# A change to a kernel

A Trainium2 kernel in raw Bass. Each change is traced through the code before it is run; then its result is given, and at the end why.

## The inputs

From the reference program:

~~~python
kernel_name = 'mk_gps_d1_gnn_r8_1ba78e'
~~~

The reference program's inputs, by name, type and shape:

~~~text
x: float32 [1250, 1024]
src: int32 [20000]
dst: int32 [20000]
L0_gnn_W_self0: float32 [1024, 1024]
L0_gnn_W_neigh0: float32 [1024, 1024]
L0_gnn_b0: float32 [1024]
L0_gnn_W_self1: float32 [1024, 1024]
L0_gnn_W_neigh1: float32 [1024, 1024]
L0_gnn_b1: float32 [1024]
L0_mix_Wq: float32 [1024, 1024]
L0_mix_bq: float32 [1024]
L0_mix_Wk: float32 [1024, 1024]
L0_mix_bk: float32 [1024]
L0_mix_Wv: float32 [1024, 1024]
L0_mix_bv: float32 [1024]
L0_mix_Wo: float32 [1024, 1024]
L0_mix_bo: float32 [1024]
L0_ffn_w_gate: float32 [384, 1024]
L0_ffn_w_up: float32 [384, 1024]
L0_ffn_w_down: float32 [1024, 384]
~~~

## The kernel

This version passes the check below. Parts that the changes do not touch are left out, as marked.

~~~python
from contextlib import ExitStack
import concourse.bass as bass
from concourse import mybir
F32 = mybir.dt.float32
F16 = mybir.dt.float16
I32 = mybir.dt.int32
ALU = mybir.AluOpType
ACT = mybir.ActivationFunctionType
AX = mybir.AxisListType
ABSMAX = bass.bass_isa.ReduceOp.max
P = 128
MAGIC = 1.5 * 2.0 ** 23
# ... lines 13 to 19 stand in the diff
    def __call__(self, ins):
# ... lines 21 to 23 left out
def build(nc, x, src, dst, Ws0, Wn0, b0, Ws1, Wn1, b1, Wq, bq, Wk, bk, Wv, bv, Wo, bo, wgate, wup, wdown, out):
    N, D = x.shape
    E = src.shape[0]
    I = wup.shape[0]
    KC = D // P
    NT = 10
    TP = N // NT
    NP = N + 6
    ET, EP = 160, E // 160
    EH = ET // 2
    NB = 4
    EMAX = ET // NB
    IC = I // P
    BLK = 32
    NBLK = D // BLK
    NF = 3 * IC
    HD = D // 2
    NR = 4
# ... lines 42 to 46 left out
    with ctx:
        top = [16512]
        def region(nbytes):
            at = top[0]
            top[0] += -(-nbytes // 32) * 32
            assert top[0] <= 229312, top[0]
            return at
# ... lines 54 to 58 left out
        def sb(name, shape, dt, offset=None):
            if offset is None:
                offset = region(size(shape, dt))
            return nc.alloc_sbuf_tensor_at(name, shape, dt, offset=offset)
        class Area:
            def __init__(self, at, end):
                self.at, self.end = at, end
            def __call__(self, name, shape, dt):
                t = nc.alloc_sbuf_tensor_at(name, shape, dt, offset=self.at)
# ... lines 68 to 74 stand in the diff
        RF = region(NR * 4096)
        RE = region(2 * 16384)
        RG = region(10240)
# ... lines 78 to 95 stand in the diff
        U = sb("U", [P, IC * N], F32, RD)
        G = sb("G", [P, IC * N], F32, RD + 15008)
        xs = sb("xs", [P, 2, D], F32, RE)
# ... lines 99 to 111 stand in the diff
        e_mm = edge("e_mm", [EH, 4], F32)
# ... lines 113 to 129 left out
        const = Area(RZ, 229312)
# ... lines 131 to 149 left out
        sv = const("sv", [P, 24], F32)
# ... lines 151 to 158 left out
        am3 = const("am3", [P, IC], F32)
# ... lines 160 to 162 left out
        s_ug = const("s_ug", [P, NF], F32)
# ... lines 164 to 169 stand in the diff
            return ps[:, b * 512:(b + n) * 512]
# ... lines 171 to 187 stand in the diff
        dve_step, act_step, pool_step = sem("dve_step"), sem("act_step"), sem("pool_step")
# ... lines 189 to 197 left out
        w_hi, raw_done = sem("w_hi"), sem("raw_done")
        xn_done = sem("xn_done")
        xn_free = [sem("xn_free0"), sem("xn_free1")]
        q_min, q_exp, k_min, k_exp = sem("q_min"), sem("q_exp"), sem("k_min"), sem("k_exp")
        v_ready, v_hi, v_lo = sem("v_ready"), sem("v_hi"), sem("v_lo")
        all_max, all_done = sem("all_max"), sem("all_done")
        h_hi, so_ok = sem("h_hi"), sem("so_ok")
        mm_done, mm_free, p_hi = sem("mm_done"), sem("mm_free"), sem("p_hi")
# ... lines 206 to 212 stand in the diff
        v2_ok, std2_ok, ln2_ok, xs2_ok, xt2_done, xt2_free = (
# ... lines 214 to 218 left out
        gate_ok, sig_ok, o_code, o_hi, o_lo = (sem(n) for n in ("gate_ok", "sig_ok", "o_code", "o_hi", "o_lo"))
# ... lines 220 to 226 stand in the diff
            items += [("product", 4 * g + i) for i in range(4)]
# ... lines 228 to 241 left out
        def turned_to(t):
            return bank(6 if t % 2 == 0 else 3, 2)
# ... lines 244 to 299 stand in the diff
            if j < IC:
# ... lines 301 to 309 stand in the diff
            return slice(c * N, (c + 1) * N)
        def rows(t):
            return slice(t * TP, (t + 1) * TP)
        block = ctx.enter_context(nc.Block())
        @block.sync
        def _(sp):
            for q, (a, h) in enumerate(((src, 0), (src, 1), (dst, 0), (dst, 1))):
# ... lines 317 to 323 stand in the diff
                kind, *of = ring[r]
                slot = raw[:, r % NR, :]
                if kind == "chunk":
                    g, i = of
                    view = XW[i].rearrange("(k p) n -> p k n", p=P)[:, :, bass.ts(g, P)]
                    sp.dma_start(slot.rearrange("p (k n) -> p k n", k=KC), view).then_inc(raw_in[r % NR], 16)
                elif kind == "max":
                    w, k = of
                    sp.dma_start(slot, MW[w][k * P:(k + 1) * P, :]).then_inc(raw_in[r % NR], 16)
                elif kind == "half":
                    w, h, j = of
                    view = MW[w].rearrange("(k p) n -> p k n", p=P)[:, 2 * j:2 * j + 2, h * HD:(h + 1) * HD]
                    sp.dma_start(slot.rearrange("p (k n) -> p k n", k=2), view).then_inc(raw_in[r % NR], 16)
                else:
                    sp.dma_start(slot.rearrange("p (k n) -> p k n", k=KC), ffn_chunk(of[0])).then_inc(
                        raw_in[r % NR], 16)
            for r in range(NR):
                load(r)
# ... lines 342 to 439 stand in the diff
            steps(pool.memset(ident32[:, :], 0.0))
# ... lines 441 to 466 left out
            def ffn_max(j):
                pool.wait_ge(fw_max, j + 1)
                pool.partition_all_reduce(ag_fw[:, j:j + 1], am_fw[:, j:j + 1], P, ABSMAX).then_inc(fw_all, 1)
            for g in range(KC):
# ... lines 471 to 489 stand in the diff
            steps = Steps(act, act_step)
            def counts(u):
                act.wait_ge(ab_done, u + 1)
                if u == 0:
                    act.wait_ge(pads_set, 1)
                act.activation(AT[:TP, :, rows(WINDOWS[u])],
# ... lines 496 to 502 stand in the diff
                steps(act.activation(xs[:TP, 0, :], x_all[:TP, t, :], ACT.Square, bias=ln[:TP, 3, t:t + 1],
# ... lines 504 to 506 left out
            act.activation(ln[:TP, 1, :], sq[:TP, :], ACT.Copy, scale=1.0 / D).then_inc(squares_ok, 1)
# ... lines 508 to 512 left out
            def xn_tile(t):
                if t >= 2:
                    act.wait_ge(xt_done, t - 1)
                act.activation(xs[:TP, t % 2, :], x_all[:TP, t, :], ACT.Identity, bias=ln[:TP, 3, t:t + 1],
                               scale=ln[:TP, 0, t:t + 1]).then_inc(xs_ok, 1)
            def turned_hi(t):
                act.wait_ge(xt_done, t + 1)
                act.activation(xnT[:, :, 0, rows(t)], turned_to(t).rearrange("p (k n) -> p k n", n=P)[:, :, 0:TP],
                               ACT.Copy).then_inc(xt_hi, 1)
# ... lines 522 to 528 stand in the diff
                        xn_tile(t + 2)
            def chunk_hi(g, i):
                c = 4 * g + i
                if i == 0:
# ... lines 533 to 539 stand in the diff
                n = half_index(w, part)
# ... lines 541 to 547 stand in the diff
                        k = 2 * j + q
                        last = act.activation(hb[:, n % 2, k, 0, :], raw[:, r % NR, q * HD:(q + 1) * HD], ACT.Copy,
                                              scale=so[:, k:k + 1])
# ... lines 551 to 562 left out
            def job(entry):
                kind, *of = entry
                if kind == "half":
                    act.wait_ge(so_ok, of[0] + 1)
                    half_hi(*of)
                elif kind == "ffn":
                    ffn_hi(*of)
# ... lines 570 to 582 left out
            for g in range(KC):
# ... lines 584 to 594 left out
                act.activation(T[:, 0, :], acc_of("product", 4 * g + 1)[:, 0:N], ACT.Identity,
                               bias=bias[:, BK, g:g + 1], scale=inv[:, par, 1:2]).then_inc(xn_free[1], 1)
                act.wait_ge(k_min, g + 1)
                act.activation(T[:, 1, :], T[:, 1, :], ACT.Exp).then_inc(k_exp, 1)
                if g + 1 < KC:
                    chunk_hi(g + 1, 1)
# ... lines 601 to 607 stand in the diff
                    counts(EARLY + g)
                if g + 1 < KC:
# ... lines 610 to 644 stand in the diff
# ... lines 645 to 708 left out
        def _(pe):
# ... lines 710 to 740 left out
            def turn_xn(t):
                pe.wait_ge(xs_ok, t + 1)
                if t >= 2:
                    pe.wait_ge(xt_free, t - 1)
                for k in range(KC):
                    mm = pe.transpose(turned_to(t)[:, k * P:k * P + TP], xs[:TP, t % 2, k * P:(k + 1) * P],
                                      ident32[:TP, :TP])
                mm.then_inc(xt_done, 1)
            for u in range(EARLY):
                if u >= 2:
                    pe.wait_ge(ab_free, u - 1 if u <= ALONE + 1 else u)
                window(u)
                if u >= ALONE:
                    turn_xn(2 * (u - ALONE))
# ... lines 755 to 763 stand in the diff
                            mm = pe.matmul(acc_of("product", c)[:, a:b], whl[:, i, wp, k, :], xnT[:, k, ap, a:b],
                                           start=(k == 0 and wp == 0 and ap == 0), stop=(k == KC - 1 and wp == 1))
                mm.then_inc(xn_done, 1)
# ... lines 767 to 802 left out
            def half_product(n, stationary):
                w, part = HALVES[n]
                for t in range(NT):
                    i = 10 * n + t
# ... lines 807 to 813 stand in the diff
                        pe.wait_ge(mm_free, i - 5)
                    for k in range(KC):
                        if t == 0 and k % 2 == 0:
                            pe.wait_ge(raw_done, at["half", w, part, k // 2] + 1)
                        for ap, wp in ((0, 0), (0, 1), (1, 0)):
                            mm = pe.matmul(bank(i % 6), stationary[:, k, ap, t * TP:t * TP + P],
                                           hb[:, n % 2, k, wp, :], start=(k == 0 and wp == 0 and ap == 0),
                                           stop=(k == KC - 1 and ap == 1))
# ... lines 822 to 843 stand in the diff
            half_product(6, hT)
# ... lines 845 to 855 left out
            for t in range(NT):
                if t < 3:
                    pe.wait_ge(mm_free, 80)
                else:
                    pe.wait_ge(ag1_free, t - 2)
                for s in range(NT):
# ... lines 862 to 868 stand in the diff
# ... lines 869 to 871 left out
            for n, (m, r) in enumerate(UG):
                lo, hi = FCOLS[r]
                pe.wait_ge(c_lo, r + 1)
# ... lines 875 to 889 stand in the diff
                    wide = P if b == N or (t + 1) * TP < b else TP
                    for c in range(2):
# ... lines 892 to 894 left out
# ... lines 895 to 901 stand in the diff
        @block.vector
        def _(dve):
# ... lines 904 to 941 left out
            def pow2(to, of, tmp):
# ... lines 943 to 945 left out
# ... lines 946 to 952 stand in the diff
                if g == 0:
                    dve.wait_ge(bias_in, 64)
# ... lines 955 to 967 left out
# ... lines 968 to 974 stand in the diff
# ... lines 975 to 1078 left out
            def ffn_split(j):
# ... lines 1080 to 1097 left out
                dve.scalar_tensor_tensor(fw16[:, 1, :, :].rearrange("p k n -> p (k n)"), flat,
                                         sv[:, S_FW:S_FW + 1], fw16[:, 0, :, :].rearrange("p k n -> p (k n)"),
# ... lines 1100 to 1106 stand in the diff
                kind, *of = entry
                if kind == "max":
                    weight_max(*of)
                elif kind == "half":
                    if of[0] not in scaled:
                        scaled.add(of[0])
                        weight_scale(of[0])
                    half_lo(*of)
                else:
                    ffn_split(*of)
            dve.memset(VT[:, :, :, N:NP], 0.0)
            for g in range(KC):
# ... lines 1119 to 1121 left out
                if g + 1 < KC:
                    prepare_max(g + 1)
# ... lines 1124 to 1131 stand in the diff
                    dve.wait_ge(deg_free, 2)
# ... lines 1133 to 1139 stand in the diff
                    chunk_lo(g + 1, 2)
                v_low(g)
                if ("window", EARLY + g) in items:
# ... lines 1143 to 1151 stand in the diff
                                           ALU.mult, ALU.add))
# ... lines 1153 to 1156 left out
            steps(dve.reciprocal(sv[:, TMP:TMP + 1], sw[:, WN0:WN0 + 1]))
# ... lines 1158 to 1173 stand in the diff
                                         ALU.subtract).then_inc(hl_ok, 1)
            for g in range(KC):
# ... lines 1176 to 1178 left out
                dve.tensor_tensor(Tg[:, g % 2, :], acc(g % 2)[:, 0:N], dinvb[:, :], ALU.mult).then_inc(ag_free[g % 2], 1)
                dve.wait_ge(ag_free[g % 2], g // 2 + 1)
# ... lines 1181 to 1242 stand in the diff
                for h in range(2):
# ... lines 1244 to 1356 left out
def kernel(**inputs):
# ... lines 1358 to 1363 left out
    for name in _INS:
        a = _np.ascontiguousarray(inputs[name])
        arrays[f"in_{name}_dram"] = a
        args.append(nc.dram_tensor(f"in_{name}_dram", a.shape, _mybir.dt.from_np(a.dtype), kind="ExternalInput").ap())
    for i, (shape, dtype) in enumerate(_OUTS):
        dt = _mybir.dt.from_np(_np.dtype(dtype))
        args.append(nc.dram_tensor(f"out_{i}_dram", shape, dt, kind="ExternalOutput").ap())
# ... lines 1371 to 1374 left out
~~~

## The check

Each version is built for the chip and then run in the instruction-level simulator with its race detector on. The run must end, and the outputs must be finite and agree with the reference within bounds. A version can fail by a data race, a semaphore race, a deadlock, NaN or inf, wrong values, a read of memory that it has not written, or a refusal by the build. The simulator fills memory that was never written with NaN and refuses most reads of bytes that still belong to an earlier tile. The race detector takes semaphore waits and drains, with what follows from them, as order. Queue order serves between TensorE's matmuls and transposes, except in the row-tile case below; on another engine it does not order a compute instruction's write after an earlier compute instruction's read, whatever the distance. It also counts as data races, when nothing orders them, two engines on one PSUM bank and 32-partition quadrant, reads included; two matmuls from different row tiles of one tiling mode into one bank and quadrant; and two Pool instructions in which different Q7 cores both read or both write the same 16 partitions, the cores being counted from each operand's start partition. A wait on an engine's compute instruction covers its earlier compute instructions. Most reads of SBUF or PSUM bytes last written under another tensor's name are refused, padding included.

## Change 1, to the kernel above

~~~diff
--- before.py
+++ after.py
@@ -13,7 +13,7 @@
 XSCALE = 1024.0
 S_H, MAX_WS, S_FW, Q_X, Q_U, Q_G, Q_GS, Q_O, S_DN, TMP, TMP2, DFAC, INV_O, INV_S = (
     0, 1, 2, 4, 6, 8, 10, 12, 14, 16, 18, 20, 21, 22)
-WN0, WO_, WN1, WS1, X2, MG, MGS, MU, MO = range(9)
+WO_, WN0, WN1, WS1, X2, MG, MGS, MU, MO = range(9)
 class Steps:
     def __init__(self, eng, sem):
         self.eng, self.sem, self.k = eng, sem, 0
@@ -68,7 +68,7 @@
                 self.at += -(-size(shape, dt) // 64) * 64
                 assert self.at <= self.end, (name, self.at - self.end)
                 return t
-        RA = region(40960)
+        RA = region(40192)
         RB = region(40960)
         RC = region(40960)
         RD = region(NT * NP * 2)
@@ -78,18 +78,18 @@
         RZ = top[0]
         xnT = sb("xnT", [P, KC, 2, NP], F16, RA)
         hT = sb("hT", [P, KC, 2, NP], F16, RA)
-        x_acc = sb("x_acc", [P, NT, D], F32, RA)
+        x2nT = sb("x2nT", [P, KC, N], F32, RA)
+        Sg = sb("Sg", [P, IC * N], F32, RA)
+        o16 = sb("o16", [P, IC, 2, NP], F16, RA + 15040)
         x_all = sb("x_all", [P, NT, D], F32, RB)
         VT = sb("VT", [P, KC, 2, NP], F16, RB)
-        P16b = sb("P16b", [P, NT, 2, D], F16, RB)
+        P16 = sb("P16", [P, NT, 2, D], F16, RB)
         codeT = sb("codeT", [P, KC, 2, N], F16, RB)
         whl = sb("whl", [P, 4, 2, KC, P], F16, RC)
         T = sb("T", [P, 2, N], F32, RC + 16384)
         Qs = sb("Qs", [P, N], F32, RC + 26400)
         S_a = sb("S_a", [P, N], F32, RC + 31424)
-        P16a = sb("P16a", [P, NT, 2, D], F16, RC)
-        w9 = sb("w9", [P, NF, 2, D], F16, RC)
-        fw16 = sb("fw16", [P, 2, KC, P], F16, RC + NF * 4096)
+        x_acc = sb("x_acc", [P, NT, D], F32, RC)
         AT = sb("AT", [P, NT, NP], F16, RD)
         raw = sb("raw", [P, NR, D], F32, RF)
         xs2 = sb("xs2", [P, 2, D], F32, RF)
@@ -99,13 +99,14 @@
         hb = sb("hb", [P, 2, KC, 2, HD], F16, RE)
         Tg = sb("Tg", [P, 2, N], F32, RE + 16384)
         S_c = sb("S_c", [P, N], F32, RE + 16384 + 10016)
-        x2nT = sb("x2nT", [P, KC, N], F32, RE)
-        Sg = sb("Sg", [P, IC * N], F32, RE)
-        o16 = sb("o16", [P, IC, 2, NP], F16, RE + 15040)
+        w8 = sb("w8", [P, NF - 1, 2, D], F16, RE)
         dinvb = sb("dinvb", [P, N], F32, RG)
         S_b = sb("S_b", [P, N], F32, RG + 5024)
-        bias_b = sb("bias_b", [P, 2, HD], F32, RG)
-        xt = sb("xt", [P, 3, HD], F32, RG + 4096)
+        bo_b = sb("bo_b", [P, D], F32, RG + 5024)
+        fw16 = sb("fw16", [P, 2, KC, P], F16, RG)
+        wst = sb("wst", [P, 2, D], F16, RG + 4096)
+        b1_hi = sb("b1_hi", [P, HD], F32, RG + 8192)
+        w_last = sb("w_last", [P, 2, D], F16, RG)
         edge = Area(RC + 16384, RC + 36480)
         e_int = edge("e_int", [EH, 4, EP], I32)
         e_f = edge("e_f", [EH, 4, EP], F32)
@@ -164,6 +165,7 @@
         dcol = const("dcol", [P, NT], F32)
         stats2 = const("stats2", [P, 2, 6], F32)
         amax2 = const("amax2", [P, 2, NT], F32)
+        b1_lo = const("b1_lo", [P, HD], F32)
         ps = ctx.enter_context(nc.psum_tensor("ps", [P, 4096], F32))
         ps16 = ps[:, :].bitcast(F16)
         def bank(b, n=1):
@@ -171,17 +173,17 @@
         def acc(par):
             return ps[:, par * 1536:par * 1536 + 1536]
         s_scr = nc.dram_tensor("s_scratch", (D, N), F32, kind="Internal").ap()
-        xm = nc.dram_tensor("xm_scratch", (N, D), F32, kind="Internal").ap()
+        w_scr = nc.dram_tensor("w_scratch", (NF, P, 2 * D), F16, kind="Internal").ap()
         def sem(name):
             return ctx.enter_context(nc.semaphore(name))
-        edges_in, bias_in, bb_in = sem("edges_in"), sem("bias_in"), sem("bb_in")
+        edges_in, bias_in, bo_in, b1_in = sem("edges_in"), sem("bias_in"), sem("bo_in"), sem("b1_in")
         x_in = [sem(f"x_in{i}") for i in range(NT)]
         raw_in = [sem(f"raw_in{i}") for i in range(NR)]
         s_out = [sem("s_out0"), sem("s_out1")]
         s_in = [sem("s_in0"), sem("s_in1")]
-        xt_in = [sem(f"xt_in{i}") for i in range(3)]
-        xt_out = [sem(f"xt_out{i}") for i in range(3)]
         xacc_in = [sem(f"xacc_in{i}") for i in range(NT)]
+        wst_out = sem("wst_out")
+        w9_in = [sem(f"w9_in{i}") for i in range(NF)]
         out_done = sem("out_done")
         ident_set, pool_set, iota_set = sem("ident_set"), sem("pool_set"), sem("iota_set")
         pads_set = sem("pads_set")
@@ -206,7 +208,7 @@
         ag_done = sem("ag_done")
         ag_free = [sem("ag_free0"), sem("ag_free1")]
         t_ok, hh_ok, hl_ok = sem("t_ok"), sem("hh_ok"), sem("hl_ok")
-        xt_b, m1_ok, gelu_ok = sem("xt_b"), sem("m1_ok"), sem("gelu_ok")
+        b1_ok, m1_ok, gelu_ok = sem("b1_ok"), sem("m1_ok"), sem("gelu_ok")
         fw_max, fw_all, fw_s, fw_hi, fwt_done, fwt_free = (
             sem(n) for n in ("fw_max", "fw_all", "fw_s", "fw_hi", "fwt_done", "fwt_free"))
         ag1_done, ag1_free = sem("ag1_done"), sem("ag1_free")
@@ -220,7 +222,7 @@
         dn_done, dn_free = sem("dn_done"), sem("dn_free")
         WINDOWS = [NT - 1 - u for u in range(NT)]
         ALONE = 3
-        EARLY = ALONE + NT // 2
+        EARLY = ALONE + NT // 2 - 1
         DEG_G = NT - EARLY
         items = []
         for g in range(KC):
@@ -244,56 +246,44 @@
         XW = (Wq, Wk, Wv, Ws0)
         MW = {WN0: Wn0, WO_: Wo, WN1: Wn1, WS1: Ws1}
         BQ, BK, BV, B0 = range(4)
-        ring = [("chunk", c // 4, c % 4) for c in range(4 * KC)]
-        at = {}
+        ring, at = [], {}
         def enter(*entry):
             at[entry] = len(ring)
             ring.append(entry)
-        for k in range(KC):
-            enter("max", WN0, k)
+        for i in range(4):
+            enter("chunk", 0, i)
+        for g in range(1, KC):
+            for i in range(4):
+                enter("chunk", g, i)
+            enter("max", WO_, g - 1)
+        enter("max", WO_, KC - 1)
         for h in range(2):
             for j in range(4):
-                enter("half", WN0, h, j)
+                enter("half", WO_, h, j)
+        jobs = {}
+        def behind(n, t, *entry):
+            enter(*entry)
+            jobs.setdefault((n, t), []).append(entry)
         for k in range(KC):
-            enter("max", WO_, k)
+            behind(0, k, "max", WN0, k)
         for j in range(4):
-            enter("half", WO_, 0, j)
+            behind(1, 2 * j, "half", WN0, 0, j)
+        for t in range(KC):
+            if t < 4:
+                behind(2, t, "half", WN0, 1, t)
+            behind(2, t, "max", WN1, t)
+        for j in range(4):
+            behind(3, 2 * j, "half", WN1, 0, j)
         for k in range(KC):
-            enter("max", WN1, k)
+            enter("max", WS1, k)
             if k >= KC - IC:
                 enter("down", k - (KC - IC))
-        for j in range(4):
-            enter("half", WO_, 1, j)
-        for j in range(3):
-            enter("ffn", j)
-        for j in range(4):
-            enter("half", WN1, 0, j)
-        for j in range(3, 6):
-            enter("ffn", j)
-        for j in range(4):
-            enter("half", WN1, 1, j)
-        for j in range(6, 9):
-            enter("ffn", j)
-        for k in range(KC):
-            enter("max", WS1, k)
-        for h in range(2):
+        for n, (w, part) in {4: (WN1, 1), 5: (WS1, 0), 6: (WS1, 1)}.items():
             for j in range(4):
-                enter("half", WS1, h, j)
-        jobs = {}
-        for k in range(KC):
-            jobs[0, k] = [("max", WO_, k)]
-        for j in range(4):
-            jobs[1, 2 + 2 * j] = [("half", WO_, 0, j)]
-        for h, (w, part) in {2: (WO_, 1), 3: (WN1, 0), 4: (WN1, 1)}.items():
-            for j in range(4):
-                jobs[h, j] = [("half", w, part, j)]
+                behind(n, j, "half", w, part, j)
             for j in range(3):
-                jobs[h, 5 + 2 * j] = [("ffn", 3 * (h - 2) + j)]
-        for j in range(4):
-            jobs[5, j] = [("max", WS1, 2 * j), ("max", WS1, 2 * j + 1)]
-            jobs[5, 5 + j] = [("half", WS1, 0, j)]
-            jobs[6, 1 + j] = [("half", WS1, 1, j)]
-        turn_at = {10 * h + 5 + 2 * j + 2: 3 * (h - 2) + j for h in (2, 3, 4) for j in range(3)}
+                behind(n, 5 + 2 * j, "ffn", 3 * (n - 4) + j)
+        turn_at = {10 * n + 5 + 2 * j + 2: 3 * (n - 4) + j for n in (4, 5, 6) for j in range(3)}
         def landed(eng, r):
             eng.wait_ge(raw_in[r % NR], 16 * (r // NR + 1))
         def ffn_chunk(j):
@@ -301,9 +291,18 @@
                 return wdown.rearrange("(t p) i -> p t i", p=P)[:, :, j * P:(j + 1) * P]
             m, b = divmod(j - IC, IC)
             return (wup, wgate)[m][b * P:(b + 1) * P, :].rearrange("p (k n) -> p k n", n=P)
-        HALVES = ((WN0, 0), (WN0, 1), (WO_, 0), (WO_, 1), (WN1, 0), (WN1, 1), (WS1, 0), (WS1, 1))
+        HALVES = ((WO_, 0), (WO_, 1), (WN0, 0), (WN0, 1), (WN1, 0), (WN1, 1), (WS1, 0), (WS1, 1))
         def half_index(w, part):
             return HALVES.index((w, part))
+        def w9(j, *of):
+            return w_last[:, of[0], of[1]] if j == NF - 1 else w8[:, j, of[0], of[1]]
+        SPLIT = TP // 16 * 16
+        def load_rows(sp, tile, of, t, done):
+            if t + 1 < NT:
+                sp.dma_start(tile[:, t, :], of[t * TP:t * TP + P, :]).then_inc(done, 32)
+            else:
+                sp.dma_start(tile[:SPLIT, t, :], of[t * TP:t * TP + SPLIT, :]).then_inc(done, 16)
+                sp.dma_start(tile[SPLIT:TP, t, :], of[t * TP + SPLIT:(t + 1) * TP, :]).then_inc(done, 16)
         def chunks(buf):
             return buf[:, :].rearrange("p (c n) -> p c n", c=IC)
         def cols(c):
@@ -317,7 +316,7 @@
                 v = a.rearrange("(r e) -> r e", e=EP)
                 sp.dma_start(e_int[:, q, :], v[h * EH:(h + 1) * EH, :]).then_inc(edges_in, 16)
             for t in range(NT):
-                sp.dma_start(x_all[:TP, t, :], x[rows(t), :]).then_inc(x_in[t], 16)
+                load_rows(sp, x_all, x, t, x_in[t])
             def load(r):
                 if r >= NR:
                     sp.wait_ge(raw_done, r - NR + 1)
@@ -342,98 +341,70 @@
             with nc.allow_non_contiguous_dma(reason="biases, a feature on each partition"):
                 for n, b in enumerate((bq, bk, bv, b0)):
                     sp.dma_start(bias[:, n, :], b.rearrange("(k p) -> p k", p=P)).then_inc(bias_in, 16)
-            for r in range(4, 8):
-                load(r)
-            def store_s(g):
-                sp.wait_ge(xn_free[1], 2 * g + 2)
-                sp.dma_start(s_scr[g * P:(g + 1) * P, :], (S_a, S_b)[g % 2][:, :]).then_inc(s_out[g % 2], 16)
-            for g in range(6):
-                for r in range(4 * g + 8, 4 * g + 12):
-                    load(r)
-                store_s(g)
-            nxt = at["max", WN0, 0]
-            for r in range(nxt, nxt + 4):
-                load(r)
-            store_s(6)
-            for r in range(nxt + 4, nxt + 16):
-                load(r)
-            store_s(7)
-            def reload_s(g):
-                if g == 0:
-                    sp.wait_ge(s_out[0], 16 * (KC // 2))
-                    sp.wait_ge(s_out[1], 16 * (KC // 2))
-                elif g == 1:
-                    sp.wait_ge(mm_done, 20)
-                else:
-                    sp.wait_ge(t_ok, g - 1)
-                sp.dma_start((S_b, S_c)[g % 2][:, :], s_scr[g * P:(g + 1) * P, :]).then_inc(s_in[g % 2], 16)
-            ahead = [at["max", WO_, 0]]
+            ahead = [NR]
             def load_ahead(n):
                 for _ in range(n):
                     if ahead[0] < len(ring):
                         load(ahead[0])
                         ahead[0] += 1
-            load_ahead(NR)
-            def after_tile(h, t):
-                load_ahead(len(jobs.get((h, t), ())))
-            for h in range(2):
+            load_ahead(4)
+            def store_s(g):
+                sp.wait_ge(xn_free[1], 2 * g + 2)
+                sp.dma_start(s_scr[g * P:(g + 1) * P, :], (S_a, S_b)[g % 2][:, :]).then_inc(s_out[g % 2], 16)
+            for g in range(KC - 1):
+                load_ahead(5)
+                store_s(g)
+            load_ahead(5)
+            store_s(KC - 1)
+            sp.wait_ge(xn_done, 4 * KC)
+            for t in range(4):
+                load_rows(sp, x_acc, x, t, xacc_in[t])
+            sp.wait_ge(v_lo, KC)
+            for q in range(2):
+                sp.wait_ge(s_out[q], 16 * (KC // 2))
+            sp.dma_start(bo_b[:, :], bo.partition_broadcast(P)).then_inc(bo_in, 16)
+            for t in range(4, NT):
+                load_rows(sp, x_acc, x, t, xacc_in[t])
+            sp.dma_start(b1_lo[:, :], b1[0:HD].partition_broadcast(P)).then_inc(b1_in, 16)
+            def after_tile(n, t):
+                load_ahead(len(jobs.get((n, t), ())))
+            def reload_s(g):
+                if g == 0:
+                    sp.wait_ge(mm_free, 20)
+                elif g == 1:
+                    sp.wait_ge(mm_done, 40)
+                else:
+                    sp.wait_ge(t_ok, g - 1)
+                sp.dma_start((S_b, S_c)[g % 2][:, :], s_scr[g * P:(g + 1) * P, :]).then_inc(s_in[g % 2], 16)
+            for n in range(4):
                 for t in range(NT):
-                    if (h, t) == (1, 0):
+                    if (n, t) == (3, 0):
                         reload_s(0)
-                    after_tile(h, t)
+                    after_tile(n, t)
             reload_s(1)
             for g in range(KC):
                 if g + 2 < KC:
                     reload_s(g + 2)
-                load_ahead(1 if g < 5 else 2)
-            def bias_half(h):
-                sp.dma_start(bias_b[:, 0, :], bo[h * HD:(h + 1) * HD].partition_broadcast(P)).then_inc(bb_in, 16)
-                sp.dma_start(bias_b[:, 1, :], b1[h * HD:(h + 1) * HD].partition_broadcast(P)).then_inc(bb_in, 16)
-            def load_xt(i, of):
-                h, t = divmod(i % 20, NT)
-                sp.dma_start(xt[:TP, i % 3, :], of[rows(t), h * HD:(h + 1) * HD]).then_inc(xt_in[i % 3], 16)
-            def store_xt(i):
-                h, t = divmod(i % 20, NT)
-                sp.dma_start(xm[rows(t), h * HD:(h + 1) * HD], xt[:TP, i % 3, :]).then_inc(xt_out[i % 3], 16)
-            sp.wait_ge(hl_ok, KC)
-            bias_half(0)
-            for i in range(3):
-                load_xt(i, x)
-            for i in range(20):
-                h, t = 2 + i // NT, i % NT
-                sp.wait_ge(mm_free, 20 + i + 1)
-                store_xt(i)
-                if i == 9:
-                    sp.wait_ge(xt_b, 10)
-                    bias_half(1)
-                if i + 3 < 20:
-                    sp.wait_ge(xt_out[i % 3], 16 * (i // 3 + 1))
-                    load_xt(i + 3, x)
-                after_tile(h, t)
-            for h in (4, 5):
+                load_ahead(1 if g < KC - IC else 2)
+            sp.wait_ge(t_ok, KC)
+            sp.dma_start(b1_hi[:, :], b1[HD:D].partition_broadcast(P)).then_inc(b1_in, 16)
+            for n in (4, 5, 6, 7):
                 for t in range(NT):
-                    after_tile(h, t)
-            for q in range(3):
-                sp.wait_ge(xt_out[q], 16 * ((20 - q + 2) // 3))
-            for i in range(20, 23):
-                load_xt(i, xm)
-            for i in range(20, 40):
-                h, t = 4 + i // NT, i % NT
-                sp.wait_ge(mm_free, 40 + i + 1)
-                store_xt(i)
-                if i + 3 < 40:
-                    sp.wait_ge(xt_out[i % 3], 16 * (i // 3 + 1))
-                    load_xt(i + 3, xm)
-                after_tile(h, t)
-            for q in range(3):
-                sp.wait_ge(xt_out[q], 16 * ((40 - q + 2) // 3))
+                    after_tile(n, t)
+                    j = turn_at.get(10 * n + t)
+                    if j is not None:
+                        sp.wait_ge(fwt_free, j + 1)
+                        sp.dma_start(w_scr[j], wst[:, :, :].rearrange("p s d -> p (s d)")).then_inc(wst_out, 16)
+            sp.wait_ge(wst_out, 16 * NF)
             sp.wait_ge(mm_done, 80)
-            for t in range(NT):
-                sp.dma_start(x_acc[:TP, t, :], xm[rows(t), :]).then_inc(xacc_in[t], 16)
+            for j in (3, 6, 4, 7, 5, 8, 0, 1, 2):
+                to = w_last[:, :, :] if j == NF - 1 else w8[:, j, :, :]
+                sp.dma_start(to.rearrange("p s d -> p (s d)"), w_scr[j]).then_inc(w9_in[j], 16)
             for t in range(NT):
                 sp.wait_ge(dn_free, 2 * t + 2)
-                sp.dma_start(out[rows(t), :], x_acc[:TP, t, :]).then_inc(out_done, 16)
-            sp.wait_ge(out_done, 16 * NT)
+                sp.dma_start(out[t * TP:t * TP + SPLIT, :], x_acc[:SPLIT, t, :]).then_inc(out_done, 16)
+                sp.dma_start(out[t * TP + SPLIT:(t + 1) * TP, :], x_acc[SPLIT:TP, t, :]).then_inc(out_done, 16)
+            sp.wait_ge(out_done, 32 * NT)
         @block.gpsimd
         def _(pool):
             steps = Steps(pool, pool_step)
@@ -471,19 +442,17 @@
                 n = 6 if g == 0 else 4
                 pool.wait_ge(group_max, g + 1)
                 pool.partition_all_reduce(ma[:, g, 0:n], mx[:, g % 2, 0:n], P, ABSMAX).then_inc(group_all, 1)
-            for e in (WN0, WO_, WN1):
+            for e in range(4):
                 whole(e)
-            for i in range(20):
-                h, t = divmod(i, NT)
-                pool.wait_ge(xt_in[i % 3], 16 * (i // 3 + 1))
-                pool.wait_ge(bb_in, 32 * (h + 1))
-                pool.tensor_tensor(xt[:TP, i % 3, :], xt[:TP, i % 3, :], bias_b[:TP, 1, :], ALU.add).then_inc(xt_b, 1)
-                for kind, *of in jobs.get((2 + h, t), ()):
-                    if kind == "ffn":
-                        ffn_max(of[0])
-            for j in range(6, 9):
+            pool.wait_ge(mm_free, 20)
+            for h, b in enumerate((b1_lo, b1_hi)):
+                pool.wait_ge(b1_in, 16 * (h + 1))
+                for t in range(NT):
+                    part = x_acc[:TP, t, h * HD:(h + 1) * HD]
+                    pool.tensor_tensor(part, part, b[:TP, :], ALU.add).then_inc(b1_ok, 1)
+            for j in range(NF):
                 ffn_max(j)
-            for e in (WS1, X2, MG, MGS, MU, MO):
+            for e in (X2, MG, MGS, MU, MO):
                 whole(e)
         @block.scalar
         def _(act):
@@ -496,7 +465,7 @@
                                acc_window(u)[:TP, 0:NT * P].rearrange("p (s n) -> p s n", n=P)[:, :, 0:TP],
                                ACT.Copy).then_inc(ab_free, 1)
             for t in range(NT):
-                act.wait_ge(x_in[t], 16)
+                act.wait_ge(x_in[t], 32)
                 steps(act.activation(xs[:TP, 0, :], x_all[:TP, t, :], ACT.Identity, accum_out=ln[:TP, 2, t:t + 1]))
             steps(act.activation(ln[:TP, 3, :], ln[:TP, 2, :], ACT.Copy, scale=-1.0 / D))
             for t in range(NT):
@@ -522,7 +491,8 @@
             xn_tile(0)
             xn_tile(1)
             for p in range(NT // 2):
-                counts(ALONE + p)
+                if ALONE + p < EARLY:
+                    counts(ALONE + p)
                 for t in (2 * p, 2 * p + 1):
                     turned_hi(t)
                     if t + 2 < NT:
@@ -533,7 +503,7 @@
                     act.wait_ge(scale_ok, g + 1)
                 if g > 0:
                     act.wait_ge(xn_done, c - 3)
-                act.activation(whl[:, i, 0, :, :].rearrange("p k n -> p (k n)"), raw[:, c % NR, :], ACT.Copy,
+                act.activation(whl[:, i, 0, :, :].rearrange("p k n -> p (k n)"), raw[:, at["chunk", g, i] % NR, :], ACT.Copy,
                                scale=sc[:, g % 2, i:i + 1]).then_inc(w_hi, 1)
             def half_hi(w, part, j):
                 r = at["half", w, part, j]
@@ -541,7 +511,7 @@
                 landed(act, r)
                 if n >= 2:
                     act.wait_ge(mm_done, 10 * (n - 1))
-                if n == 3:
+                if n == 5:
                     act.wait_ge(hl_ok, KC)
                 if w == WO_:
                     for q in range(2):
@@ -601,7 +571,7 @@
                     chunk_hi(g + 1, 2)
                 else:
                     for j in range(4):
-                        job(("half", WN0, 0, j))
+                        job(("half", WO_, 0, j))
                 v_high(g)
                 s_out_tile(g)
                 if ("window", EARLY + g) in items:
@@ -610,35 +580,31 @@
                     chunk_hi(g + 1, 3)
                 else:
                     for j in range(4):
-                        job(("half", WN0, 1, j))
-            def p_high(i, P16, scale):
+                        job(("half", WO_, 1, j))
+            def behind_tile(i):
+                for entry in jobs.get(divmod(i, NT), ()):
+                    job(entry)
+            for i in range(20):
+                act.wait_ge(m1_ok, i + 1)
+                b = bank(i % 6)[:TP, :]
+                act.activation(b, b, ACT.Gelu_apprx_tanh).then_inc(gelu_ok, 1)
+                behind_tile(i)
+            def p_high(i, scale):
                 h, t = divmod(i % 20, NT)
                 act.wait_ge(mm_done, i + 1)
-                if i < 20 and t == 4 and h == 0:
-                    act.wait_ge(v_lo, KC)
-                    act.wait_ge(s_out[0], 16 * (KC // 2))
                 act.activation(P16[:TP, t, 0, h * HD:(h + 1) * HD], bank(i % 6)[:TP, :], ACT.Copy,
                                scale=scale).then_inc(p_hi, 1)
-            for i in range(20):
-                p_high(i, P16a, 2.0 ** -20)
-                for entry in jobs.get(divmod(i, NT), ()):
-                    job(entry)
+            for i in range(20, 40):
+                p_high(i, 2.0 ** -20)
+                behind_tile(i)
             for g in range(KC):
                 act.wait_ge(t_ok, g + 1)
                 act.activation(hT[:, g, 0, 0:N], Tg[:, g % 2, :], ACT.Relu).then_inc(hh_ok, 1)
-            for i in range(20):
-                act.wait_ge(m1_ok, i + 1)
-                b = bank((20 + i) % 6)[:TP, :]
-                act.activation(b, b, ACT.Gelu_apprx_tanh).then_inc(gelu_ok, 1)
-                for entry in jobs.get((2 + i // NT, i % NT), ()):
-                    job(entry)
             for i in range(40, 60):
-                p_high(i, P16b, 2.0 ** -25)
-                for entry in jobs.get(divmod(i, NT), ()):
-                    job(entry)
+                p_high(i, 2.0 ** -25)
+                behind_tile(i)
             for i in range(60, 80):
-                for entry in jobs.get(divmod(i, NT), ()):
-                    job(entry)
+                behind_tile(i)
             for t in range(NT):
                 act.wait_ge(v2_ok, t + 1)
                 act.activation(ln[:TP, 1, t:t + 1], ln[:TP, 0, t:t + 1], ACT.Sqrt).then_inc(std2_ok, 1)
@@ -755,9 +721,11 @@
                     if u == ALONE:
                         pe.wait_ge(ab_free, ALONE + 1)
                     turn_xn(2 * (u - ALONE) + 1)
+            turn_xn(NT - 2)
+            turn_xn(NT - 1)
             def product(c):
                 i = c % 4
-                pe.wait_ge(raw_done, c + 1)
+                pe.wait_ge(raw_done, at["chunk", c // 4, i] + 1)
                 for k in range(KC):
                     for wp, ap in ((0, 0), (0, 1), (1, 0)):
                         for a, b in NCOLS:
@@ -807,7 +775,7 @@
                     if n == 0 and t < 6:
                         item_freed(pe, len(items) - 2)
                         item_freed(pe, len(items) - 1)
-                    elif n == 2 and t < 6:
+                    elif n == 4 and t < 6:
                         pe.wait_ge(ag_free[0], KC // 2)
                         pe.wait_ge(ag_free[1], KC // 2)
                     else:
@@ -822,22 +790,22 @@
                     mm.then_inc(mm_done, 1)
                     if i in turn_at:
                         turn_ffn(turn_at[i])
-            half_product(0, xnT)
-            half_product(1, xnT)
+            pe.wait_ge(v_lo, KC)
+            half_product(0, VT)
+            half_product(1, VT)
+            half_product(2, xnT)
+            half_product(3, xnT)
             for g in range(KC):
                 if g < 2:
-                    pe.wait_ge(mm_free, 20)
+                    pe.wait_ge(mm_free, 40)
                 else:
                     pe.wait_ge(ag_free[g % 2], g // 2)
                 for s in range(NT):
                     for part in range(2):
                         for a, b in NCOLS:
-                            mm = pe.matmul(acc(g % 2)[:, a:b], P16a[:TP, s, part, bass.ts(g, P)], AT[:TP, s, a:b],
+                            mm = pe.matmul(acc(g % 2)[:, a:b], P16[:TP, s, part, bass.ts(g, P)], AT[:TP, s, a:b],
                                            start=(s == 0 and part == 0), stop=(s == NT - 1 and part == 1))
                 mm.then_inc(ag_done, 1)
-            pe.wait_ge(v_lo, KC)
-            half_product(2, VT)
-            half_product(3, VT)
             pe.wait_ge(hl_ok, KC)
             half_product(4, hT)
             half_product(5, hT)
@@ -862,7 +830,7 @@
                     for part in range(2):
                         for h in range(2):
                             mm = pe.matmul(bank(2 * (t % 3) + h), AT[:TP, s, t * TP:t * TP + P],
-                                           P16b[:TP, s, part, h * HD:(h + 1) * HD],
+                                           P16[:TP, s, part, h * HD:(h + 1) * HD],
                                            start=(s == 0 and part == 0), stop=(s == NT - 1 and part == 1))
                 mm.then_inc(ag1_done, 1)
                 if t > 0:
@@ -875,15 +843,19 @@
                 if n >= 2:
                     pe.wait_ge(ug_free[n % 2], n // 2)
                 for b in range(IC):
+                    if r == 0:
+                        pe.wait_ge(w9_in[IC + IC * m + b], 16)
                     for k in range(KC):
                         for wp, ap in ((0, 0), (0, 1), (1, 0)):
                             mm = pe.matmul(acc(n % 2)[:, b * 512:b * 512 + hi - lo],
-                                           w9[:, IC + IC * m + b, wp, k * P:(k + 1) * P],
+                                           w9(IC + IC * m + b, wp, slice(k * P, (k + 1) * P)),
                                            codeT[:, k, ap, lo:hi], start=(k == 0 and wp == 0 and ap == 0),
                                            stop=(k == KC - 1 and wp == 1))
                 mm.then_inc(ug_done, 1)
             pe.wait_ge(ug_free[0], 3)
             pe.wait_ge(ug_free[1], 3)
+            for j in range(IC):
+                pe.wait_ge(w9_in[j], 16)
             for r, (a, b) in enumerate(FCOLS):
                 pe.wait_ge(o_lo, r + 1)
                 for t in range(a // TP, b // TP):
@@ -895,7 +867,7 @@
                         for k in range(IC):
                             for ap, wp in ((0, 0), (0, 1), (1, 0)):
                                 mm = pe.matmul(bank(i % 6)[:wide, :], o16[:, k, ap, t * TP:t * TP + wide],
-                                               w9[:, k, wp, c * HD:(c + 1) * HD],
+                                               w9(k, wp, slice(c * HD, (c + 1) * HD)),
                                                start=(k == 0 and wp == 0 and ap == 0),
                                                stop=(k == IC - 1 and ap == 1))
                         mm.then_inc(dn_done, 1)
@@ -946,7 +918,7 @@
                 steps(dve.tensor_scalar(to, tmp, 8192.0, None, ALU.mult))
             def prepare_max(g):
                 for i in range(4):
-                    r = 4 * g + i
+                    r = at["chunk", g, i]
                     landed(dve, r)
                     last = dve.tensor_reduce(mx[:, g % 2, i:i + 1], raw[:, r % NR, :], AX.X, ALU.max,
                                              apply_absolute_value=True)
@@ -968,7 +940,7 @@
             def chunk_lo(g, i):
                 c = 4 * g + i
                 dve.wait_ge(w_hi, c + 1)
-                dve.scalar_tensor_tensor(whl[:, i, 1, :, :].rearrange("p k n -> p (k n)"), raw[:, c % NR, :],
+                dve.scalar_tensor_tensor(whl[:, i, 1, :, :].rearrange("p k n -> p (k n)"), raw[:, at["chunk", g, i] % NR, :],
                                          sc[:, g % 2, i:i + 1], whl[:, i, 0, :, :].rearrange("p k n -> p (k n)"),
                                          ALU.mult, ALU.subtract).then_inc(raw_done, 1)
             def window(u):
@@ -1100,7 +1072,9 @@
                                          ALU.mult, ALU.subtract).then_inc(raw_done, 1)
             def ffn_turned(j):
                 dve.wait_ge(fwt_done, j + 1)
-                dve.tensor_copy(w9[:, j, :, :].rearrange("p s d -> p (s d)"),
+                if j > 0:
+                    dve.wait_ge(wst_out, 16 * j)
+                dve.tensor_copy(wst[:, :, :].rearrange("p s d -> p (s d)"),
                                 ps16[:, 6 * 1024:8 * 1024]).then_inc(fwt_free, 1)
             scaled = set()
             def job(entry):
@@ -1124,8 +1098,7 @@
                     prepare_scale(g + 1)
                     chunk_lo(g + 1, 0)
                 else:
-                    for k in range(KC):
-                        job(("max", WN0, k))
+                    job(("max", WO_, KC - 1))
                 k_part(g)
                 if g == DEG_G:
                     degrees(1024, N, 2)
@@ -1133,7 +1106,7 @@
                     dve.reciprocal(dinvb[:, :], dinvb[:, :]).then_inc(dinv_ok, 1)
                 if g + 1 == KC:
                     for j in range(4):
-                        job(("half", WN0, 0, j))
+                        job(("half", WO_, 0, j))
                 v_part(g)
                 if g + 1 < KC:
                     chunk_lo(g + 1, 1)
@@ -1143,9 +1116,44 @@
                     window(EARLY + g)
                 if g + 1 < KC:
                     chunk_lo(g + 1, 3)
+                    job(("max", WO_, g))
                 else:
                     for j in range(4):
-                        job(("half", WN0, 1, j))
+                        job(("half", WO_, 1, j))
+            def turned(i):
+                if i - 1 in turn_at:
+                    ffn_turned(turn_at[i - 1])
+            def behind_tile(i):
+                for entry in jobs.get(divmod(i, NT), ()):
+                    job(entry)
+            def mix_in(i):
+                dve.wait_ge(mm_done, i + 1)
+                dve.wait_ge(bo_in, 16)
+                b = bank(i % 6)[:TP, :]
+                h = i // NT
+                dve.scalar_tensor_tensor(b, b, sv[:TP, INV_O:INV_O + 1], bo_b[:TP, h * HD:(h + 1) * HD], ALU.mult,
+                                         ALU.add).then_inc(m1_ok, 1)
+            def mix_out(i):
+                h, t = divmod(i, NT)
+                to = x_acc[:TP, t, h * HD:(h + 1) * HD]
+                dve.wait_ge(gelu_ok, i + 1)
+                dve.wait_ge(xacc_in[t], 32)
+                dve.tensor_tensor(to, bank(i % 6)[:TP, :], to, ALU.add).then_inc(mm_free, 1)
+            for i in range(20):
+                mix_in(i)
+                if i > 0:
+                    mix_out(i - 1)
+                behind_tile(i)
+            mix_out(19)
+            def p_low(i, scale):
+                h, t = divmod(i % 20, NT)
+                at_p = slice(h * HD, (h + 1) * HD)
+                dve.wait_ge(p_hi, i - 19)
+                dve.scalar_tensor_tensor(P16[:TP, t, 1, at_p], bank(i % 6)[:TP, :], scale, P16[:TP, t, 0, at_p],
+                                         ALU.mult, ALU.subtract).then_inc(mm_free, 1)
+            for i in range(20, 40):
+                p_low(i, 2.0 ** -20)
+                behind_tile(i)
             steps(dve.tensor_reduce(sv[:, MAX_WS:MAX_WS + 1], ma[:, :, 3:4].rearrange("p g i -> p (g i)"), AX.X, ALU.max))
             steps(dve.tensor_tensor(sv[:, TMP2:TMP2 + 1], sv[:, MAX_WS:MAX_WS + 1], ag[:, WN0:WN0 + 1], ALU.add))
             steps(dve.scalar_tensor_tensor(sv[:, TMP2:TMP2 + 1], sv[:, TMP2:TMP2 + 1], float(D), ma[:, 0, 5:6],
@@ -1158,16 +1166,6 @@
             steps(dve.tensor_scalar(sv[:, DFAC:DFAC + 1], sv[:, TMP:TMP + 1], sv[:, S_H:S_H + 1], 2.0 ** 20 / XSCALE,
                                     ALU.mult, ALU.mult))
             steps(dve.tensor_scalar(dinvb[:, :], dinvb[:, :], sv[:, DFAC:DFAC + 1], None, ALU.mult))
-            def p_low(i, P16, scale):
-                h, t = divmod(i % 20, NT)
-                at_p = slice(h * HD, (h + 1) * HD)
-                dve.wait_ge(p_hi, i + 1 if i < 20 else i - 19)
-                dve.scalar_tensor_tensor(P16[:TP, t, 1, at_p], bank(i % 6)[:TP, :], scale, P16[:TP, t, 0, at_p],
-                                         ALU.mult, ALU.subtract).then_inc(mm_free, 1)
-            for i in range(20):
-                p_low(i, P16a, 2.0 ** -20)
-                for entry in jobs.get(divmod(i, NT), ()):
-                    job(entry)
             def h_low(g):
                 dve.wait_ge(hh_ok, g + 1)
                 dve.scalar_tensor_tensor(hT[:, g, 1, 0:N], Tg[:, g % 2, :], 0.0, hT[:, g, 0, 0:N], ALU.max,
@@ -1181,62 +1179,37 @@
                 dve.wait_ge(s_in[g % 2], 16 * (g // 2 + 1))
                 dve.scalar_tensor_tensor(Tg[:, g % 2, :], (S_b, S_c)[g % 2][:, :], sv[:, S_H:S_H + 1], Tg[:, g % 2, :],
                                          ALU.mult, ALU.add).then_inc(t_ok, 1)
-                job(("max", WN1, g))
-                if g >= 5:
-                    r = at["down", g - 5]
+                job(("max", WS1, g))
+                if g >= KC - IC:
+                    r = at["down", g - (KC - IC)]
                     landed(dve, r)
-                    dve.tensor_reduce(am3[:, g - 5:g - 4], raw[:, r % NR, :], AX.X, ALU.max,
+                    dve.tensor_reduce(am3[:, g - (KC - IC):g - (KC - IC) + 1], raw[:, r % NR, :], AX.X, ALU.max,
                                       apply_absolute_value=True).then_inc(raw_done, 1)
                 h_low(g)
             dve.wait_ge(raw_done, at["down", IC - 1] + 1)
             steps(dve.tensor_reduce(am1[:, :], am3[:, :], AX.X, ALU.max))
             steps(dve.tensor_copy(am_fw[:, 0:IC], am1[:, :].to_broadcast([P, IC])))
-            def mix_in(i):
-                dve.wait_ge(mm_done, 20 + i + 1)
-                dve.wait_ge(bb_in, 32 * (i // NT + 1))
-                b = bank((20 + i) % 6)[:TP, :]
-                dve.scalar_tensor_tensor(b, b, sv[:TP, INV_O:INV_O + 1], bias_b[:TP, 0, :], ALU.mult,
-                                         ALU.add).then_inc(m1_ok, 1)
-            def mix_out(i):
-                dve.wait_ge(gelu_ok, i + 1)
-                dve.wait_ge(xt_b, i + 1)
-                dve.tensor_tensor(xt[:TP, i % 3, :], bank((20 + i) % 6)[:TP, :], xt[:TP, i % 3, :],
-                                  ALU.add).then_inc(mm_free, 1)
-            def turned(i):
-                if i - 1 in turn_at:
-                    ffn_turned(turn_at[i - 1])
-            for i in range(20):
-                mix_in(i)
-                if i > 0 and i != NT:
-                    mix_out(i - 1)
-                turned(20 + i)
-                for entry in jobs.get((2 + i // NT, i % NT), ()):
-                    job(entry)
-                if i == NT - 1:
-                    mix_out(i)
-            mix_out(19)
             for i in range(40, 60):
-                p_low(i, P16b, 2.0 ** -25)
+                p_low(i, 2.0 ** -25)
                 turned(i)
-                for entry in jobs.get(divmod(i, NT), ()):
-                    job(entry)
+                behind_tile(i)
             steps(dve.tensor_tensor(sv[:, TMP:TMP + 1], sv[:, S_H:S_H + 1], sw[:, WN1:WN1 + 1], ALU.mult))
             steps(dve.reciprocal(sv[:, TMP2:TMP2 + 1], sv[:, TMP:TMP + 1]))
             steps(dve.tensor_scalar(dcol[:TP, :], dcol[:TP, :], sv[:TP, TMP2:TMP2 + 1], 2.0 ** 25, ALU.mult, ALU.mult))
             steps(dve.tensor_tensor(sv[:, TMP:TMP + 1], sv[:, S_H:S_H + 1], sw[:, WS1:WS1 + 1], ALU.mult))
             steps(dve.reciprocal(sv[:, INV_S:INV_S + 1], sv[:, TMP:TMP + 1]))
             for i in range(60, 80):
-                q = i - 40
+                h, t = divmod(i - 60, NT)
+                to = x_acc[:TP, t, h * HD:(h + 1) * HD]
                 dve.wait_ge(mm_done, i + 1)
-                dve.wait_ge(xt_in[q % 3], 16 * (q // 3 + 1))
-                dve.scalar_tensor_tensor(xt[:TP, q % 3, :], bank(i % 6)[:TP, :], sv[:TP, INV_S:INV_S + 1],
-                                         xt[:TP, q % 3, :], ALU.mult, ALU.add).then_inc(mm_free, 1)
-                for entry in jobs.get(divmod(i, NT), ()):
-                    job(entry)
+                dve.wait_ge(b1_ok, i - 59)
+                dve.scalar_tensor_tensor(to, bank(i % 6)[:TP, :], sv[:TP, INV_S:INV_S + 1], to, ALU.mult,
+                                         ALU.add).then_inc(mm_free, 1)
+                turned(i)
+                behind_tile(i)
             for t in range(NT):
                 row = x_acc[:TP, t, :]
                 dve.wait_ge(ag1_done, t + 1)
-                dve.wait_ge(xacc_in[t], 16)
                 dve.scalar_tensor_tensor(row, bank(2 * (t % 3), 2)[:TP, :], dcol[:TP, t:t + 1], row, ALU.mult,
                                          ALU.add).then_inc(ag1_free, 1)
                 dve.wait_ge(ag1_free, t + 1)
~~~

### Trace

1. The diff, hunk by hunk.
   - `WO_` and `WN0` swap, to 0 and 1.
   - RA shrinks by 768 bytes. `x2nT`, `Sg` and `o16` move to RA, `x_acc` to RC, and `w8` is new in RE. RG gains `bo_b`, `fw16`, `wst`, `b1_hi` and `w_last`; const gains `b1_lo`.
   - `xm` is replaced by `w_scr`. New semaphores are `bo_in`, `b1_in`, `wst_out`, `w9_in` and `b1_ok`.
   - `EARLY` becomes 7.
   - `ring` and `jobs` are rebuilt and `HALVES` starts with `WO_`. `load_rows` and `w9()` are new.
   - SP is rewritten: chunk/max loads, `x_acc` loads, bias loads, S reloads, `w_scr` stores and reloads, split output stores.
   - Pool runs four `whole`, then 20 adds of b1 into `x_acc`.
   - ACT, PE and DVE run the output projection first, then the aggregation, with `mix_in`/`mix_out` moved up.

2. Sizes. `G` at RD + 15008 with IC = 3 fits N = 1250, so TP = 125, NP = 1256, KC = 8, D = 1024. `xnT` takes 8·2·1256·2 = 40192, exactly RA. `x2nT` takes 40000. `o16` ends at 15040 + 15072 = 30112. `w8` takes 8·4096 = 32768, all of RE. In RG, `b1_hi` ends at 8192 + 2048 = 10240 and `bo_b` at 9120. RZ becomes 223136, leaving const 6176 bytes against 5408 before, while `b1_lo` asks 2048. The const list is partly left out, so no total can be formed.

3. Is the ring free of deadlock? Entries are 4 + 7·5 + 1 + 8 = 48 up to the `WO_` halves. SP loads 4, 4, 7·5 and 5, which is 48. For g = 0, r = 12 waits for raw_done 9, which includes max 0 at r = 8, done at the end of DVE's iteration 0. DVE's iteration 1 needs r = 9..12. For g = 6, r = 42 waits for 39, reached at the end of iteration 6. The last, r = 47, waits for 44, after the first half's four pieces. It progresses.

4. `load_rows`: t = 8 reads rows 1000..1127, inside 1250. t = 9 uses SPLIT = 112, with 112 and 13 rows. Each tile's semaphore totals 32 and readers wait for 32, so either two DMAs or one increment of 32 must be complete. This closes.

5. `x_acc` over `whl`, `T`, `Qs`, `S_a`. Tiles 0..3 occupy RC..+16384, the bytes of `whl`, and SP first runs `wait_ge(xn_done, 4 * KC)`, past all products. Tiles 4..9 cover `T`, `Qs` and `S_a`; they follow `v_lo` 8 and both `s_out` at 64. The printed uses of those names precede these points.

6. RG lifetimes. `bo_b` overlies `S_b` after its stores have landed. `reload_s(0)` then waits for mm_free 20, which follows `mix_in(19)`. `S_c` waits for mm_done 40, after hb slot 1 of half 3 is finished. Half 5 waits for `hl_ok`. `b1_hi` overlies the tail of `S_b` after t_ok 8. `wst` overlies the end of `dinvb` and part of `S_b`; DVE has waited for `ag_free` and `hh_ok` by then. `w_last` replaces `fw16` after wst_out 144, which implies every transpose is done.

7. `wst_out`: DVE waits for 16·j before writing `wst` for j, and SP stores j only after fwt_free j + 1. Only one store is in flight. The waits at 47, 49, 51, ..., 71 fall one tile before DVE's `turned`, whose raw pieces are already loaded. No cycle appears.

8. Order of weight maxima: WO, WN0, WN1, WS1 matches indices 0..3 for `so_ok` and `whole`. Max WO 7 and its first half now precede `v_part(7)`. Whether `weight_max` needs a value from `v_part` is in left-out lines. `INV_O` could not have been set at old lines 1153 to 1156, because WO had no scale there; a place in `weight_scale` fits. PE and ACT cover all ten turned tiles with EARLY = 7; DVE's matching loop is left out.

9. `b1_in` carries two DMAs. SP issues `sp.dma_start(b1_lo[:, :], ...).then_inc(b1_in, 16)` after the `x_acc` loads. Much later, after `sp.wait_ge(t_ok, KC)`, it issues the DMA into `b1_hi`, also `.then_inc(b1_in, 16)`. Pool runs `pool.wait_ge(b1_in, 16 * (h + 1))`, so 16 and then 32. Is the first wait finished, or the first DMA known complete, before the second is issued?
   - SP never waits on `b1_in`.
   - The only waiter is Pool, and its wait for 16 stands after `whole(3)`, which needs the WS1 maximum.
   - DVE's `job(("max", WS1, 7))` stands after the instruction that raises t_ok to 8. So Pool's first wait comes after t_ok 8, exactly the value that releases the second DMA.
   - Pool's `b1_ok` does not feed t_ok. DVE first waits for `b1_ok` at i = 60.

   The second DMA is thus in flight or complete, unordered with Pool's wait for 16. The DMA page of the Trainium skill says completion is not first-in first-out per issuing engine, and that two DMAs in flight on one semaphore can fill each other's count. The wait for 16 can be met by increments of either DMA, `b1_hi`'s alone included. The read of `b1_lo` would then be unordered too.

10. Could elapsed time close this? The first DMA is issued long before t_ok 8, so values will probably be right, but elapsed time is not order. The neighbours show the contrast: `raw_in` slots are ordered by `raw_done`, `s_in` reloads by `t_ok`, whose producer waited on `s_in`, and `w9_in`, `xacc_in` and `x_in` are separate per tile. Only `b1_in` has an intermediate wait with the next DMA ungated.

11. Remaining places. `mix_out` waits for `gelu_ok` and xacc_in 32 before mm_free. `P16` in RB starts at i = 20, after mm_done 21, so PE has finished with `VT`. `w8` loads wait for mm_done 80, past the last read of hb. `x2nT` over RA comes after hT's last product, through mm_done. These close.

12. Weighing: the shared semaphore is unordered on every schedule and is a property of the waits, not of timing. The left-out DVE lines are only possible trouble. The forecast is a semaphore race on `b1_in`, with the `b1_lo` read depending on it.

Verdict before the run: it fails with a semaphore race (chance of passing: 17 in 100).

### Result

The version passed the check.

## Why change 1 passed

A near version failed with a data race:

~~~text
RaceCondition: Single-core race (core 0)
READ(raw_64) without proper synchronization with prior op WRITE(raw_64) that updates raw_in0 to 64, but this READ only waited on raw_in0 >= 48. The prior op is SDMA packets on HWDGE queue of SP (qSPDynamicHW) engines 0,1,2,3,4,5,6,7,8,9,10,11,12,13,14,15 (#31 on engine 0).
Prior Instruction I-178 :  SP DMACopy wait:S[raw_done]>=9 out=[dt.float32@raw_64_set:[[4096, 128], [128, 8], [1, 128]]] in=[dt.float32@in_L0_gnn_W_self0_dram_set+256:[[1024, 128], [131072, 8], [1, 128]]] queue=qSPDynamicHW mode=Copy oob_is_err=True cce_op=AluOpType.bypass single_packet=False ant_dge_precooked=True  update:S[raw_in0]+=16
[cut]
~~~

From that version to this one:

~~~diff
--- before.py
+++ after.py
@@ -504,5 +504,5 @@
                 if g > 0:
                     act.wait_ge(xn_done, c - 3)
-                act.activation(whl[:, i, 0, :, :].rearrange("p k n -> p (k n)"), raw[:, c % NR, :], ACT.Copy,
+                act.activation(whl[:, i, 0, :, :].rearrange("p k n -> p (k n)"), raw[:, at["chunk", g, i] % NR, :], ACT.Copy,
                                scale=sc[:, g % 2, i:i + 1]).then_inc(w_hi, 1)
             def half_hi(w, part, j):
@@ -726,5 +726,5 @@
             def product(c):
                 i = c % 4
-                pe.wait_ge(raw_done, c + 1)
+                pe.wait_ge(raw_done, at["chunk", c // 4, i] + 1)
                 for k in range(KC):
                     for wp, ap in ((0, 0), (0, 1), (1, 0)):
@@ -919,5 +919,5 @@
             def prepare_max(g):
                 for i in range(4):
-                    r = 4 * g + i
+                    r = at["chunk", g, i]
                     landed(dve, r)
                     last = dve.tensor_reduce(mx[:, g % 2, i:i + 1], raw[:, r % NR, :], AX.X, ALU.max,
@@ -941,5 +941,5 @@
                 c = 4 * g + i
                 dve.wait_ge(w_hi, c + 1)
-                dve.scalar_tensor_tensor(whl[:, i, 1, :, :].rearrange("p k n -> p (k n)"), raw[:, c % NR, :],
+                dve.scalar_tensor_tensor(whl[:, i, 1, :, :].rearrange("p k n -> p (k n)"), raw[:, at["chunk", g, i] % NR, :],
                                          sc[:, g % 2, i:i + 1], whl[:, i, 0, :, :].rearrange("p k n -> p (k n)"),
                                          ALU.mult, ALU.subtract).then_inc(raw_done, 1)
~~~

The easiest place to break was the numbering of the ring. Each `enter("max", WO_, g - 1)` stands behind chunk group g, so group 2 occupies entries 9 to 12, while `4 * g + i` gives 8 to 11. `prepare_max` now takes `r = at["chunk", g, i]`. It waits for the right load, and entry 12 in slot 0 waits for raw_in0 at 64. ACT and `chunk_lo` read the same mapped slot, and PE waits for `at["chunk", c // 4, i] + 1`.

The near version's message fits the old index. I-178 loads `Ws0` at column 256: chunk 3 of group 2, entry 12. It waits for raw_done 9, which `job(("max", WO_, 0))` supplies at the end of DVE's first iteration. The reader waited only for raw_in0 48, entry 8. It is likely the `tensor_reduce` of `prepare_max(2)` with `r = 8`; the message does not name it.

The rule comes from message and code: a read must be ordered, by semaphore waits and drains with what follows from them, behind the load that last writes its slot.

`b1_in` holds too. Before raising `t_ok` to 8, DVE waits for the full `s_in` of reloads issued after the `b1_lo` DMA. Both kinds spread 128 partitions over all 16 engines. By the skill page on DMA, each increment lands only after that engine's earlier writes.

On a chip. No chip run of this version is shown, and a pass in the simulator leaves that open.

The trace in hindsight. Step 9 went wrong: "The second DMA is thus in flight or complete, unordered with Pool's wait for 16." It took the lack of an SP wait on `b1_in` for a lack of order. SP issues `b1_hi` only after `sp.wait_ge(t_ok, KC)`, and each `t_ok` follows `dve.wait_ge(s_in[g % 2], 16 * (g // 2 + 1))`. Those reloads are later, 16-engine DMAs from SP, so the first bias load and its 16 increments have landed before the second is issued. The page's warning concerns two DMAs in flight, or a later DMA on fewer engines; neither applies here.

Step 10's "elapsed time is not order" missed the same chain, and its statement that the next DMA is "ungated" is false. Step 12's certainty falls with it.

Step 3 counted the ring correctly and used entries 9 to 12, but only for progress. No step checked the four places that turn a chunk into a slot or a count, where the near version broke. `b1_in` was the trace's only named fault, and the passing version does not have it.

To carry over. When entries are inserted into a shared load ring, recompute the slot and count at every reader. Before calling a reused DMA semaphore racy, check whether a waited later DMA of the same queue, over the same 16 engines, already proves the first one landed.
